# A change to a kernel

A Trainium2 kernel in Tile. Each change is traced through the code before it is run; then its result is given, and at the end why.

## The inputs

From the reference program:

~~~python
kernel_name = 'mk_conv_attn_hybrid_d4_conv_nchw256_a631f3'
~~~

The reference program's inputs, by name, type and shape:

~~~text
x: float32 [2, 256, 32, 32]
L0_conv_Wq: float32 [256, 256]
L0_conv_bq: float32 [256]
L0_conv_Wk: float32 [256, 256]
L0_conv_bk: float32 [256]
L0_conv_Wv: float32 [256, 256]
L0_conv_bv: float32 [256]
L0_conv_Wo: float32 [256, 256]
L0_conv_bo: float32 [256]
L1_conv_gn_w: float32 [256]
L1_conv_gn_b: float32 [256]
L1_conv_w_in: float32 [1536, 256]
L1_conv_w_out: float32 [256, 512]
L1_conv_b_out: float32 [256]
L2_attn_w_qkv: float32 [768, 256]
L2_attn_b_qkv: float32 [768]
L2_attn_rel_pos: float32 [8, 127]
L2_attn_w_out: float32 [256, 256]
L2_attn_b_out: float32 [256]
L2_ffn_Wr: float32 [256, 8]
L2_ffn_br: float32 [8]
L2_ffn_ln_g: float32 [8, 256]
L2_ffn_ln_b: float32 [8, 256]
L2_ffn_W1: float32 [8, 256, 1024]
L2_ffn_b1: float32 [8, 1024]
L2_ffn_W2: float32 [8, 1024, 256]
L2_ffn_b2: float32 [8, 256]
L3_attn_Wt: float32 [256, 32]
L3_attn_Wx: float32 [256, 32]
L3_attn_bh: float32 [32]
L3_attn_Wa: float32 [32, 1]
L3_attn_ba: float32 [1]
L3_ffn_gate_w: float32 [256, 8]
L3_ffn_gate_b: float32 [8]
L3_ffn_W1: float32 [8, 256, 512]
L3_ffn_b1: float32 [8, 512]
L3_ffn_W2: float32 [8, 512, 256]
L3_ffn_b2: float32 [8, 256]
~~~

## The kernel

This version passes the check below. Parts that the changes do not touch are left out, as marked.

~~~python
from contextlib import ExitStack
import numpy as np
import concourse.bacc as bacc
import concourse.bass as bass
import concourse.tile as tile
from concourse import mybir
from concourse._compat import with_exitstack
from concourse.bass_utils import run_bass_kernel_spmd
from concourse.masks import make_identity
F32 = mybir.dt.float32
I32 = mybir.dt.int32
U32 = mybir.dt.uint32
# ... lines 13 to 16 left out
P = 128
B, C, N = 2, 256, 1024
T = B * N
NT = T // P
CC = C // P
CH = 512
NCH = T // CH
WIN = 64
SHIFT = WIN // 2
E = 8
IT = N // P
TILE = 128
GROUPS = {
    (2, 0): range(0, IT), (2, 1): range(IT, NT),
    (3, 0): range(0, IT), (3, 1): range(IT, IT + IT // 2), (3, 2): range(IT + IT // 2, NT),
}
BACK = (2, 1), (3, 1)
FOLLOWS = {(2, 1), (3, 1), (3, 2)}
SLOT_TILES = {IT: 2 * N // TILE + E - 1, IT // 2: N // TILE + E - 1}
NTILES = SLOT_TILES[IT]
LANES = 3
# ... lines 38 to 47 stand in the diff
    def __init__(self, ctx, tc, ins, out):
        self.tc, self.nc, self.ins, self.out = tc, tc.nc, ins, out
        nc = self.nc
        self.const = ctx.enter_context(tc.tile_pool(name="const", bufs=1))
        self.small = ctx.enter_context(tc.tile_pool(name="small", bufs=4))
        self.ident = self.const.tile([P, P], F32, name="ident")
        make_identity(nc, self.ident)
    def load(self, pool, name, view=None, shape=None, engine=None, **kw):
        src = self.ins[name]
        if view is not None:
            src = src.rearrange(view, **kw)
        t = pool.tile(list(shape or src.shape), F32, name=f"sb_{name}")
        (engine or self.nc.sync).dma_start(out=t, in_=src)
        return t
    def load_row(self, pool, name):
        src = self.ins[name]
        t = pool.tile([P, src.shape[0]], F32, name=f"sb_{name}")
        self.nc.scalar.dma_start(out=t, in_=src.partition_broadcast(P))
        return t
    def rsqrt(self, var, eps):
        nc = self.nc
        n = var.shape[1]
# ... lines 70 to 75 left out
    def shared_attention(self, qT, kT, v, v_odd, ctx, done):
        tc, nc = self.tc, self.nc
        S, G, B, LATE = 32, P // 32, N // 32, 8
        DIRECT = (B - LATE) * S
# ... lines 80 to 83 left out
        sb = ctx.enter_context(tc.tile_pool(name="sa_sb", bufs=2))
# ... lines 85 to 87 left out
        names = "least got shift total parts scores weights late sums rec norm"
        least, got, shift, total, parts, scores, weights, late, sums, rec, norm = ({} for _ in names.split())
# ... lines 90 to 114 left out
        def reduce(m):
            h = m % 2
            nc.vector.tensor_reduce(least[m // 2][:, 1, h : h + 1], scores[m][1], AX.X, ALU.min)
            if h == 1:
                got[m // 2] = gather(least.pop(m // 2), 2, "sa_got")
        def spread_least(k):
            t = self.small.tile([S, 2], F32, name="sa_min")
            nc.vector.tensor_reduce(t, got.pop(k), AX.X, ALU.min)
            shift[k] = self.small.tile([P, 2], F32, name="sa_shift")
            for c in range(G):
                nc.sync.dma_start(out=shift[k][S * c : S * (c + 1)], in_=t)
        def weigh(m):
# ... lines 127 to 129 left out
            for r in range(2):
                nc.scalar.activation(
                    scores[m][r], scores[m][r], AF.Exp, bias=shift[m // 2][:, r : r + 1], scale=-1.0,
# ... lines 133 to 151 left out
        def value(m):
# ... lines 153 to 155 left out
            for t in range(B // 4):
                for k in range(2):
                    b = B // 2 * k + B // 4 * j + t
                    at = B * h + b
                    if b < B - LATE:
# ... lines 161 to 166 left out
                    nc.tensor.matmul(
                        sums[i][64 * k : 64 * (k + 1)], lhsT=values, rhs=w,
                        start=(h == 0 and j == 0 and t == 0), stop=(h == 1 and j == 1 and t == B // 4 - 1),
                    )
        def invert(i):
# ... lines 172 to 175 left out
            shape = [S, 4, S]
            nc.gpsimd.tensor_tensor(
                rec[i], self.ident[0:S, 0:S].unsqueeze(1).to_broadcast(shape), broadcast(r, shape), ALU.mult
# ... lines 179 to 212 left out
    def layer0(self, xT):
        tc, nc = self.tc, self.nc
        with ExitStack() as ctx:
# ... lines 216 to 219 left out
            v = big.tile([P, NT, C], F32, name="v")
# ... lines 221 to 223 left out
            ) as psum:
# ... lines 225 to 227 left out
                wo = w.tile([P, 4, C], F32, name="sb_wo")
# ... lines 229 to 243 left out
                st = xp.tile([P, CC * B, 2, 6], F32, name="gn_st")
                mv = xp.tile([P, CC * B, 2], F32, name="gn_mv")
                for c in range(CC):
                    for b in range(B):
                        for k in range(2):
                            at = b * N + k * CH
                            nc.vector.bn_stats(st[:, c * B + b, k, :], xT[:, c, at : at + CH])
                        nc.vector.bn_aggr(mv[:, c * B + b, :], st[:, c * B + b])
# ... lines 252 to 255 left out
                for c in range(CC):
                    for b in range(B):
                        j = c * B + b
# ... lines 259 to 262 left out
                for weight, to in ((wk, kT), (wq, qT)):
                    for o in range(CC):
                        for t in range(NCH):
# ... lines 266 to 273 left out
                            if to is qT:
# ... lines 275 to 287 left out
                for i in range(NT):
                    ps = psum.tile([P, C], F32, name="ps_v", tag="ps_row")
# ... lines 290 to 300 left out
                for t in range(8):
                    ps = psum.tile([P, C], F32, name="ps_v", tag="ps_row")
# ... lines 303 to 309 left out
            zero = big.tile([P, C], F32, name="zero")
            nc.gpsimd.memset(zero, 0.0)
            for slots in self.slots_in:
                for m in range(NTILES):
                    nc.gpsimd.dma_start(out=slots[m * P : (m + 1) * P, :], in_=zero)
            outs = {}
            oT = ctx.enter_context(tc.tile_pool(name="l0_oT", bufs=1))
            def done(i, sums, norm, psum):
                per = C // 32
                t, at = i // per, (i % per) * 32
                if at == 0:
                    outs[t] = oT.tile([P, 4, C], F32, name="oT")
                nc.vector.tensor_tensor(outs[t][:, :, at : at + 32], sums, norm, ALU.mult)
                if at + 32 < C:
                    return
                for o in range(CC):
                    ps = psum.tile([P, C], F32, name="ps_out", tag="ps_t")
# ... lines 327 to 331 left out
                    x = xT[:, o, t * C : (t + 1) * C]
                    nc.vector.scalar_tensor_tensor(x, ps, bo[:, o : o + 1], x, ALU.add, ALU.add)
            self.shared_attention(qT, kT, v, v_odd, ctx, done)
    def pool_stats(self, pool, psum, mv, average, tag="ps_row"):
        nc = self.nc
        n = mv.shape[1]
        out = []
        d = pool.tile([P, n], F32, name="gs_d")
        for step in range(2):
            ps = psum.tile([P, n], F32, name="ps_gs", tag=tag)
            average(ps, mv[:, :, 0] if step == 0 else d)
            got = pool.tile([P, n], F32, name=f"gs_{step}")
            nc.vector.tensor_copy(got, ps)
            out.append(got)
            if step == 0:
                nc.vector.tensor_tensor(d, mv[:, :, 0], got, ALU.subtract)
# ... lines 348 to 356 left out
    def layer1(self, xT, t, mv_t):
        tc, nc = self.tc, self.nc
        HID, S, H, QB = 512, 32, 4, 256
        BLOCKS, SLOTS = N // S, 2 * B * N // 64
        with ExitStack() as ctx:
            w = ctx.enter_context(tc.tile_pool(name="l1_w", bufs=1))
            sb = ctx.enter_context(tc.tile_pool(name="l1_sb", bufs=2))
# ... lines 364 to 368 left out
            nc.gpsimd.memset(whole, 1.0 / C)
# ... lines 370 to 375 left out
            st = w.tile([P, CC * B, 2, 6], F32, name="gn_st")
            mv = w.tile([P, CC * B, 2], F32, name="gn_mv")
            for c in range(CC):
                for b in range(B):
                    for k in range(2):
                        at = b * N + k * CH
                        nc.vector.bn_stats(st[:, c * B + b, k, :], xT[:, c, at : at + CH])
                    nc.vector.bn_aggr(mv[:, c * B + b, :], st[:, c * B + b])
            def average(ps, rows):
                for o in range(CC):
                    for c in range(CC):
                        nc.tensor.matmul(
                            ps[:, o * B : (o + 1) * B], lhsT=whole, rhs=rows[:, c * B : (c + 1) * B],
# ... lines 389 to 392 left out
            shift = w.tile([P, CC * B], F32, name="gn_shift")
            by_image = lambda a: a.rearrange("p (c b) -> p c b", b=B)
            channel = lambda a: broadcast(a, [P, CC, B])
            nc.vector.tensor_tensor(by_image(scale), by_image(scale), channel(gn_w), ALU.mult)
            nc.vector.tensor_tensor(shift, mean, scale, ALU.mult)
            nc.vector.tensor_tensor(by_image(shift), channel(gn_b), by_image(shift), ALU.subtract)
            xn, v, oT, q, k = {}, {}, {}, {}, {}
            def image(b, engine):
                xn[b] = sb.tile([P, CC, N], F32, name="xn", bufs=1)
                for c in range(CC):
                    j = c * B + b
                    to, x = xn[b][:, c, :], xT[:, c, b * N : (b + 1) * N]
                    by, plus = scale[:, j : j + 1], shift[:, j : j + 1]
                    if engine is nc.vector:
                        engine.tensor_scalar(to, x, by, plus, ALU.mult, ALU.add)
                    else:
                        engine.activation(to, x, AF.Identity, bias=plus, scale=by)
            def swap(to):
                for r in range(2):
                    nc.sync.dma_start(out=to[64 * r : 64 * r + 64, 1], in_=to[64 - 64 * r : 128 - 64 * r, 0])
            def keys(b, quad, p, half):
                def job(ps):
# ... lines 415 to 417 left out
                    to = k[b, quad][:, :, p, cols]
# ... lines 419 to 423 left out
                    def take():
                        nc.scalar.copy(to[:, 0], ps)
                        swap(to)
                    return take
                return job
            def queries(b, quad, n):
                def job(ps):
                    to = q[b, quad, n] = sb.tile([P, 2, 2, QB], F32, name="qh", bufs=3)
# ... lines 432 to 439 left out
                    def take():
                        nc.scalar.activation(to[:, 0], ps, AF.Copy, scale=-0.125)
                        swap(to)
# ... lines 443 to 463 left out
            def output(m):
                def job(ps):
# ... lines 466 to 473 left out
                    def take():
                        for o in range(CC):
                            at = b * N + n * QB
                            to = xT[:, o, at : at + QB]
                            pairs = ((to[:, P:], ps[:, o, :P]), (to[:, :P], ps[:, o, P:])) if crossed(m) else (
                                (to, ps[:, o]),
# ... lines 480 to 490 left out
            scores, least, total, shares, spread, sums = {}, {}, {}, {}, {}, {}
# ... lines 492 to 524 left out
            def invert(m):
                rec = self.small.tile([P, 8], F32, name="l1_rec")
                nc.vector.reciprocal(rec, total.pop(m))
                shares[m] = sb.tile([P, 8, S], F32, name="shares")
                shape = [P, 8, S]
                nc.gpsimd.tensor_tensor(
                    shares[m], eye.unsqueeze(1).to_broadcast(shape), broadcast(rec, shape), ALU.mult
                )
            def value(m, k):
                b, quad = m // 8, m // 4 % 2
                if k == 0:
                    sums[m] = banks("ps_o")
                    x = shares.pop(m).rearrange("p n q -> p (n q)")
# ... lines 538 to 540 left out
                x, steps = ring[:, lo : hi + 1 : hi - lo], BLOCKS // 4
                for t in range(steps * k, steps * (k + 1)):
# ... lines 543 to 563 left out
            def tokens(b, n):
                def job(ps):
# ... lines 566 to 571 left out
                    to = t[:, first : first + 2, :].rearrange("p i (c d) -> p i c d", c=CC)
                    ready.extend((first, first + 1))
                    return lambda: nc.scalar.copy(to, ps)
                return job
            def stats():
                i, st = ready.pop(0), self.small.tile([P, 6], F32, name="tok_st")
                nc.vector.bn_stats(st, t[:, i, :])
                nc.vector.bn_aggr(mv_t[:, i, :], st)
            K, Q, V, O, X = keys, queries, values, output, tokens
# ... lines 581 to 598 left out
            ready = []
            image(0, nc.vector)
            with tc.manual_schedule():
# ... lines 602 to 605 left out
                for n in range(SLOTS + 6):
# ... lines 607 to 643 left out
                    if n > SHARE and ready:
                        stats()
                while ready:
                    stats()
    def window_attention(self, t, late):
        tc, nc = self.tc, self.nc
        H, D = 8, 32
        with ExitStack() as ctx:
            w = ctx.enter_context(tc.tile_pool(name="wa_w", bufs=1))
            sb = ctx.enter_context(tc.tile_pool(name="wa_sb", bufs=2))
            psum = lambda name, bufs: ctx.enter_context(tc.tile_pool(name=name, bufs=bufs, space=PSUM))
            p_mm, p_s, p_av = psum("wa_mm", 3), psum("wa_s", 1), psum("wa_av", 1)
            late.misc = lambda shape, name: p_mm.tile(shape, F32, name=name, tag="ps_mm")
# ... lines 657 to 661 left out
            turned = w.tile([P, H, WIN], F32, name="turned")
            bias = w.tile([P, H, WIN], F32, name="bias")
            last = w.tile([P, H, WIN], F32, name="last")
            for r in range(2):
                nc.sync.dma_start(
                    out=turned[WIN * r : WIN * (r + 1)],
                    in_=bass.AP(rel.tensor, rel.offset, [[1, WIN], [2 * WIN - 1, H], [1, WIN]]),
                )
            for o in range(CC):
                nc.vector.tensor_copy(bias[:, o::CC, :], turned[:, 4 * o : 4 * o + 4, ::-1])
# ... lines 672 to 679 left out
            def normed(b):
                u = w.tile([P, IT, C], F32, name="u")
# ... lines 682 to 690 left out
                for half in range(2):
                    for c in range(CC):
                        ps = late.misc([P, 4, P], "ps_tr")
                        for j in range(4):
                            nc.tensor.transpose(ps[:, j, :], u[:, 4 * half + j, c * P : (c + 1) * P], self.ident)
                        to = uT[b][:, c, half * CH : (half + 1) * CH].rearrange("p (k t) -> p k t", t=P)
                        (nc.scalar.copy if c else nc.vector.tensor_copy)(to, ps)
                        yield
            def project(g, part):
# ... lines 700 to 702 left out
                ps = late.misc([P, CH], "ps_qk")
# ... lines 704 to 708 left out
                to = (q if part < CC else k)[g][:, part % CC, :]
                if part < CC:
                    nc.scalar.activation(to, ps, AF.Identity, bias=b_qk[:, part : part + 1])
                else:
                    nc.vector.tensor_scalar(to, ps, b_qk[:, part : part + 1], None, ALU.add)
# ... lines 714 to 742 left out
            def value(i):
                x = uT[i // IT][:, :, i % IT * P : (i % IT + 1) * P]
                v[i] = sb.tile([P, C], F32, name="va", bufs=4)
                ps = late.misc([P, C], "ps_va")
                for c in range(CC):
                    nc.tensor.matmul(
                        ps, lhsT=x[:, c, :], rhs=w_qkv[:, c, 2 * C :], start=(c == 0), stop=(c == CC - 1)
                    )
                nc.vector.tensor_tensor(v[i], ps, b_v, ALU.add)
            def turn(i):
                pT[i] = sb.tile([P, H, P], F32, name="ptT")
                for half in range(2):
                    ps = late.misc([P, H // 2, P], "ps_pt")
# ... lines 756 to 771 left out
            def output(i):
                x = o.pop(i)
                ps = late.misc([P, C], "ps_wo")
# ... lines 775 to 778 left out
                y = sb.tile([P, C], F32, name="y")
# ... lines 780 to 783 left out
            route, other = late.dispatch(2, 0), normed(1)
# ... lines 785 to 806 left out
    def run(self):
        tc, nc, ins = self.tc, self.nc, self.ins
        with ExitStack() as ctx:
            dram = ctx.enter_context(tc.tile_pool(name="slots", bufs=1, space=bass.MemoryType.DRAM))
            self.slots_in, self.slots_out = (
                [dram.tile([NTILES * TILE, C], F32, name=f"slots_{n}{b}") for b in range(B)] for n in ("in", "out")
            )
            with tc.tile_pool(name="xT", bufs=1, side="right") as xp:
                xT = xp.tile([P, CC, T], F32, name="xT")
                for b in range(B):
# ... lines 817 to 822 left out
                t = tok.tile([P, NT, C], F32, name="t")
# ... lines 824 to 826 left out
            late.run(self.window_attention(t, late))
class Late:
    def __init__(self, ctx, stack, t):
# ... lines 830 to 832 left out
        self.w = ctx.enter_context(tc.tile_pool(name="late_w", bufs=1))
        self.early = ctx.enter_context(tc.tile_pool(name="early_sb", bufs=2))
        self.made = {}
        self.u, self.uT, self.logits, self.routes, self.affine, self.kT, self.qb = ({} for _ in range(7))
        tl = lambda name, shape: self.w.tile(shape, F32, name=name)
        self.wr = {l: stack.load(self.w, n, "(c p) e -> p c e", p=P) for l, n in ((2, "wr"), (3, "gate_w"))}
        self.br = {l: stack.load_row(self.w, n) for l, n in ((2, "br"), (3, "gate_b"))}
        self.b2 = {l: stack.load(self.w, f"l{l}_b2") for l in (2, 3)}
        self.ln = stack.load(self.w, "l2_ln")
        iota = lambda t, pattern, base, step: nc.gpsimd.iota(
            t, pattern=pattern, base=base, channel_multiplier=step, allow_small_or_imprecise_dtypes=True
        )
        self.rank, self.number, self.limits = (tl(n, [P, E]) for n in ("rank", "number", "limits"))
        iota(self.number, [[1, E]], 0, 0)
        self.part = tl("part", [P, 1])
        iota(self.rank, [[-1, E]], E, 0)
        iota(self.limits, [[TILE, IT]], 0, 0)
        self.tiles = {}
        for key, tokens in GROUPS.items():
# ... lines 852 to 860 stand in the diff
        nc.gpsimd.memset(self.ones, 1.0)
        nc.gpsimd.affine_select(
            self.before, self.ones, pattern=[[1, P]], compare_op=ALU.is_ge, fill=0.0, base=-1, channel_multiplier=-1
        )
        U, R = 32, 4
        self.proj = {}
        for n in ("wt", "wx"):
            self.proj[n] = self.w.tile([P, CC, R, U], F32, name=f"sb_{n}")
            for r in range(R):
                nc.sync.dma_start(
                    out=self.proj[n][:, :, r, :], in_=self.ins[n].rearrange("(c p) u -> p c u", p=P)
                )
        self.bh, wa = (tl(f"sb_{n}", [P, 1]) for n in ("bh", "wa"))
        for r in range(R):
            for n, to in (("bh", self.bh), ("wa", wa)):
                nc.sync.dma_start(out=to[r * U : (r + 1) * U, :], in_=self.ins[n])
        self.ba = stack.load_row(self.w, "ba")
        G = U // R
        self.pick = tl("pick", [P, G, U])
# ... lines 880 to 886 left out
    def inverse_root(self, var, eps):
        nc, n = self.nc, var.shape[1]
        tl = lambda name, dt=F32: self.early.tile([P, n], dt, name=name)
        x, half, a = tl("ir_x"), tl("ir_half", I32), tl("ir_a")
        y = tl("ir_y", I32)
# ... lines 892 to 900 left out
    def norm(self, dst, src, tiles):
        nc, n = self.nc, len(tiles)
        st, mv = (self.early.tile([P, n, k], F32, name=f"n_{m}{n}") for k, m in ((6, "st"), (2, "mv")))
        for k, i in enumerate(tiles):
# ... lines 905 to 907 left out
        self.scale(dst, src, tiles, mv)
        yield 5.0
    def scale(self, dst, src, tiles, mv):
        nc = self.nc
        rs = self.inverse_root(mv[:, :, 1], 1e-5)
        for k, i in enumerate(tiles):
# ... lines 914 to 916 left out
    def channels(self, key, tiles):
        nc = self.nc
        self.uT[key] = self.early.tile([P, CC, CH], F32, name="uT")
        for c in range(CC):
            ps = self.misc([P, 4, P], "ps_tr")
            for k, i in enumerate(tiles):
                nc.tensor.transpose(ps[:, k, :], self.u[key][:, i, c * P : (c + 1) * P], self.ident)
            nc.vector.tensor_copy(self.uT[key][:, c, :].rearrange("p (k t) -> p k t", t=P), ps)
    def normed(self, key, tokens, half):
        tiles = range(4 * half, 4 * half + 4)
        if half == 0:
            self.u_of(key, len(tokens))
        yield from self.norm(
            lambda i: self.u[key][:, i, :], lambda i: self.t[:, tokens[i], :], tiles
        )
        self.channels(key, tiles)
        yield 4.0
    def u_of(self, key, n):
        self.u[key] = self.early.tile([P, IT, C], F32, name="u", bufs=3)[:, :n, :]
    def gate(self, l, b, half):
        nc, key = self.nc, (l, b)
# ... lines 938 to 940 left out
        shape, lg = [P, 4, E], self.logits[key][:, 4 * half : 4 * half + 4, :]
        ps = self.misc(shape, "ps_router")
# ... lines 943 to 948 left out
        nc.vector.tensor_tensor(lg, ps, self.br[l].unsqueeze(1).to_broadcast(shape), ALU.add)
        yield 3.0
    def dispatch(self, *key, done=0):
        l, b = key
        tokens = GROUPS[key]
        n = len(tokens)
        for half in range(done, n // 4):
            yield from self.gate(l, b, half)
        yield from self.route(key, n)
        u = self.u[key]
        if l == 2:
            yield from self.norm(lambda i: u[:, i, :], lambda i: u[:, i, :], range(n))
        p, shares, slots, rows = self.routes[key]
        nc = self.nc
        before = []
        for i in range(n):
            for slot in slots:
                ins = nc.gpsimd.indirect_dma_start(
                    out=self.stack.slots_in[b % 2],
                    out_offset=bass.IndirectOffsetOnAxis(ap=slot[:, i : i + 1], axis=0),
                    in_=u[:, i, :], in_offset=None,
                ).ins
                for other in before:
                    self.tc.declare_no_dep(ins, other, reason="a slot takes one token")
                before.append(ins)
            yield None if l == 2 else 0.5
        if l == 2:
            yield from self.shift(*key)
    def shift(self, *key):
        nc, t, l, tokens, p = self.nc, self.t, key[0], GROUPS[key], self.routes[key][0]
        for first in range(0, len(tokens), 4):
            ps = self.misc([E, 4, P], "ps_wT")
            for k in range(4):
                nc.tensor.transpose(ps[:, k, :], p[:, first + k, :], self.ident)
            wT = self.early.tile([E, 4, P], F32, name="wT", bufs=1)
            nc.vector.tensor_copy(wT, ps)
            yield
            yield
            for k in range(0, 4, 2):
                ps = self.misc([P, 2, C], "ps_b2")
                for r in range(2):
                    nc.tensor.matmul(ps[:, r, :], lhsT=wT[:, k + r, :], rhs=self.b2[l], start=True, stop=True)
                at = tokens[first + k]
                nc.vector.tensor_tensor(t[:, at : at + 2, :], t[:, at : at + 2, :], ps, ALU.add)
                yield
    def route(self, key, count):
        nc, l, lg = self.nc, key[0], self.logits[key]
        shape, slot_tiles = [P, count, E], SLOT_TILES[count]
        tl = lambda name, s=shape, dt=F32, bufs=1: self.early.tile(s, dt, name=name, bufs=bufs)
# ... lines 998 to 1004 stand in the diff
        yield soon
        yield soon
        nc.scalar.activation(lg, lg, AF.Exp)
        yield soon
        nc.vector.tensor_reduce(one, lg, AX.X, ALU.add)
        nc.vector.reciprocal(one, one)
        nc.vector.tensor_tensor(p, lg, broadcast(one, shape), ALU.mult)
        left = p
        for hot in (h0, h1):
            nc.vector.tensor_reduce(one, left, AX.X, ALU.max)
            nc.vector.tensor_tensor(eq, left, broadcast(one, shape), ALU.is_equal)
            nc.vector.tensor_tensor(eq, eq, over_tokens(self.rank), ALU.mult)
            nc.vector.tensor_reduce(one, eq, AX.X, ALU.max)
            nc.vector.tensor_tensor(hot, over_tokens(self.rank), broadcast(one, shape), ALU.is_equal)
            if hot is h0:
                nc.vector.scalar_tensor_tensor(lg, hot, -2.0, p, ALU.mult, ALU.add)
                left = lg
            yield None if l == 2 else 2.5
# ... lines 1023 to 1025 left out
        inside, counts = tl("rt_inside"), tl("rt_counts")
        for to, ones in ((inside, self.before), (counts, self.ones)):
            ps = self.misc(shape, "ps_counts")
            nc.tensor.matmul(flat(ps), lhsT=ones, rhs=flat(both), start=True, stop=True)
            nc.vector.tensor_copy(to, ps)
        yield soon
        a, k, n = tl("rt_a"), tl("rt_b"), 1
        nc.vector.tensor_copy(a, counts)
        while n < count:
            nc.vector.tensor_copy(k[:, :n], a[:, :n])
            nc.vector.tensor_tensor(k[:, n:], a[:, n:], a[:, : count - n], ALU.add)
            a, k, n = k, a, 2 * n
        total = a[:, count - 1, :]
        over, need = tl("rt_over", [P, E, count]), tl("rt_need", [P, E])
        nc.vector.tensor_tensor(
            over, broadcast(total, [P, E, count]), over_tokens(self.limits[:, :count], [P, E, count]), ALU.is_gt
        )
        nc.vector.tensor_reduce(need, over, AX.X, ALU.add)
        yield soon
        ends, spare, n = tl("rt_ends", [P, E]), tl("rt_spare", [P, E]), 1
        nc.vector.tensor_copy(ends, need)
        while n < E:
            nc.vector.tensor_copy(spare[:, :n], ends[:, :n])
            nc.vector.tensor_tensor(spare[:, n:], ends[:, n:], ends[:, : E - n], ALU.add)
            ends, spare, n = spare, ends, 2 * n
        nc.vector.tensor_tensor(spare, ends, need, ALU.subtract)
        nc.vector.tensor_scalar(spare, spare, float(TILE), None, ALU.mult)
        nc.vector.tensor_tensor(k, a, counts, ALU.subtract)
        nc.vector.tensor_tensor(k, k, inside, ALU.add)
        nc.vector.tensor_tensor(k, k, over_tokens(spare), ALU.add)
        slots, shares = [], []
# ... lines 1057 to 1063 stand in the diff
        whose, index = tl("rt_whose", shape_t), tl("rt_index", [P, slot_tiles])
        nc.vector.tensor_tensor(whose, over_tokens(ends, shape_t), broadcast(self.tiles[slot_tiles, key in BACK][:, :slot_tiles], shape_t), ALU.is_le)
        nc.vector.tensor_reduce(index, whose, AX.X, ALU.add)
        nc.vector.tensor_scalar(index, index, float(E - 1), None, ALU.min)
        if l == 2:
            nc.vector.tensor_tensor(
                whose, over_tokens(self.number, shape_t), broadcast(index, shape_t), ALU.is_equal
            )
        same, latest = tl("rt_same", [P, slot_tiles]), self.latest[l]
        nc.vector.tensor_tensor(
            same[:, LANES:], index[:, LANES:], index[:, : slot_tiles - LANES], ALU.is_equal
        )
        if key in FOLLOWS:
# ... lines 1077 to 1083 stand in the diff
        nc.vector.scalar_tensor_tensor(index, same, float(E * P), index, ALU.mult, ALU.add)
        rows = tl("rt_rows", [P, slot_tiles], U32, 2)
        nc.vector.tensor_copy(rows, index)
        yield soon
        if l == 2:
            picked = tl("rt_picked", shape_t)
            self.affine[key] = tl("rt_affine", [P, 2 * CC, slot_tiles], F32, 2)
            table = self.ln.rearrange("p a c e -> p (a c) e")
            for n in range(2 * CC):
                nc.vector.tensor_tensor(picked, whose, over_tokens(table[:, n, :], shape_t), ALU.mult)
                nc.vector.tensor_reduce(self.affine[key][:, n, :], picked, AX.X, ALU.add)
                yield
        nc.vector.tensor_tensor(p, p, both, ALU.mult)
        if l == 2:
            nc.vector.tensor_reduce(one, p, AX.X, ALU.add)
            nc.vector.reciprocal(one, one)
# ... lines 1100 to 1106 stand in the diff
    def experts(self, *key):
        nc, sb, (l, b) = self.nc, self.sb, key
        packed = [self.ins[f"l{l}_{n}"] for n in ("up", "down")]
        hid = {2: 1024, 3: 512}[l]
        HB = hid // P
        slot_tiles = SLOT_TILES[len(GROUPS[key])]
        rows = self.routes[key][3]
        xs, ys = self.stack.slots_in[b % 2], self.stack.slots_out[b % 2]
        raw, turned, hidden, waiting, back = {}, {}, {}, [], key in BACK
# ... lines 1116 to 1122 stand in the diff
                bounds_check=E * P - 1, oob_is_err=False,
            )
        def inputs(m):
            if m >= slot_tiles:
                return
            raw[m] = sb.tile([P, C], F32, name="xr", bufs=3)
            at = slot_tile(m, slot_tiles, back) * TILE
            nc.sync.dma_start(out=raw[m], in_=xs[at : at + TILE, :])
        def turn(m):
            if m >= slot_tiles:
                return
            x, ps = sb.tile([P, CC, TILE], F32, name="xe"), self.p_x.tile([P, CC, TILE], F32, name="ps_x")
            r = raw.pop(m)
            for c in range(CC):
                nc.tensor.transpose(ps[:, c, :], r[:, c * P : (c + 1) * P], self.ident)
            if l == 2:
                at = self.affine[key][:, :, m : m + 1]
                for c in range(CC):
                    nc.vector.tensor_scalar(
                        x[:, c, :], ps[:, c, :], at[:, c], at[:, CC + c], ALU.mult, ALU.add
                    )
            else:
                nc.vector.tensor_copy(x, ps)
            turned[m] = x
        def activate():
            while waiting:
# ... lines 1149 to 1155 stand in the diff
            ps = self.p_h.tile([P, 4, TILE], F32, name="ps_h")
            for j in range(4):
                at = (4 * k + j) * P
                for c in range(CC):
                    nc.tensor.matmul(
                        ps[:, j, :], lhsT=a[:, c, at : at + P], rhs=x[:, c, :],
                        start=(c == 0), stop=(c == CC - 1),
                    )
            h = sb.tile([P, 4, TILE], F32, name="hb")
            nc.vector.tensor_tensor(h, ps, broadcast(b1[:, 4 * k : 4 * k + 4], [P, 4, TILE]), ALU.add)
            activate()
# ... lines 1167 to 1173 stand in the diff
                    ps, lhsT=h[:, j, :], rhs=w2[:, j, :], start=(j == 0), stop=(j == HB - 1)
                )
            y = sb.tile([P, C], F32, name="y")
            nc.vector.tensor_copy(y, ps)
            at = slot_tile(m, slot_tiles, back) * TILE
            nc.sync.dma_start(out=ys[at : at + TILE, :], in_=y)
        for m in range(3):
            inputs(m)
            fetch(m, 0)
            if m < 2:
                fetch(m, 1)
        yield 0.1
        turn(0)
        for k in range(HB // 4):
            up(0, k)
            if k == 0:
                turn(1)
            yield
        for m in range(slot_tiles):
# ... lines 1193 to 1195 left out
            if m + 1 < slot_tiles:
                for k in range(HB // 4):
# ... lines 1198 to 1205 left out
    def collect(self, *key):
        nc, sb, t, (l, b) = self.nc, self.sb, self.t, key
        tokens, wide = GROUPS[key], key in ((2, 0), (3, 2))
        shares, slots = self.routes[key][1:3]
        n, got = len(tokens), {}
        def place(i):
            if not wide:
                return [sb.tile([P, C], F32, name="got", bufs=8) for _ in slots]
            if i % 2 == 0:
                self.wide = sb.tile([P, 2, CH], F32, name="th", bufs=8)
            return [self.wide[:, i % 2, k * C : (k + 1) * C] for k in range(2)]
        def gather(i):
            got[i] = place(i)
            for y, slot in zip(got[i], slots):
                nc.gpsimd.indirect_dma_start(
                    out=y, out_offset=None, in_=self.stack.slots_out[b % 2],
                    in_offset=bass.IndirectOffsetOnAxis(ap=slot[:, i : i + 1], axis=0),
                )
        def add(i):
            to = t[:, tokens[i], :]
# ... lines 1226 to 1232 stand in the diff
                )
            nc.vector.bn_stats(st[0][:, i % 4, :], to)
            nc.vector.bn_aggr(mv[i // 4][:, i % 4, :], st[0][:, i % 4, :])
        a, st, mv = ("a", b), {}, {}
        scale = lambda half: self.scale(
            lambda i: self.u[a][:, i, :], lambda i: t[:, tokens[i], :], range(4 * half, 4 * half + 4), mv[half]
        )
        channels = lambda half: self.channels(a, range(4 * half, 4 * half + 4))
        if l == 2:
            self.u_of(a, n)
# ... lines 1243 to 1256 stand in the diff
                gather(i)
            yield 8.5
            for i in range(n):
                add(i)
                yield 2.5
                if i == 3:
                    scale(0)
                if i == 5:
                    channels(0)
                if i == 6:
                    self.project(b, 0)
            yield 1.0
        else:
            for i in range(4):
                gather(i)
            yield 15.0
            for i in range(4):
                add(i)
                gather(i + 4)
                yield 2.5
            scale(0)
            yield 5.0
            channels(0)
            yield 4.0
            self.project(b, 0)
            yield 5.0
            for i in range(4, n):
                add(i)
                yield 1.5
        scale(1)
        yield 4.5
        channels(1)
        yield 3.0
        self.project(b, 1)
# ... lines 1291 to 1297 stand in the diff
        nc.vector.tensor_copy(y, ps)
        to = self.stack.out[b].rearrange("(c p) n -> p c n", p=P)
        n = min(P, N - SHIFT - at)
        nc.sync.dma_start(out=to[:, :, at + SHIFT : at + SHIFT + n], in_=y[:, :, :n])
        if n < P:
            nc.sync.dma_start(out=to[:, :, : P - n], in_=y[:, :, n:])
    def project(self, b, half):
        nc, U, R = self.nc, 32, 4
        if half == 0:
            self.qb[b] = self.sb.tile([P, IT, U], F32, name="qb")
            self.kT[b] = self.sb.tile([P, N], F32, name="kT")
        cols = slice(half * CH, (half + 1) * CH)
        for n in ("wx", "wt"):
            ps = self.misc([P, CH], "ps_p")
            for c in range(CC):
                nc.tensor.matmul(
                    ps, lhsT=self.proj[n][:, c].rearrange("p r u -> p (r u)"), rhs=self.uT["a", b][:, c, :],
                    start=(c == 0), stop=(c == CC - 1),
                )
# ... lines 1317 to 1326 left out
    def additive(self, b):
        nc, sb, U, G = self.nc, self.sb, 32, 8
# ... lines 1329 to 1332 left out
        def tanh(s):
            tanhs[s] = []
            for c in range(P // U):
# ... lines 1336 to 1338 left out
                tanhs[s].append(h)
# ... lines 1340 to 1356 left out
        def softmax(tiles):
            cols = slice(tiles[0], tiles[-1] + 1)
            nc.vector.tensor_scalar(m[:, cols], m[:, cols], self.ba, None, ALU.add)
            nc.vector.tensor_scalar(nb[:, cols], m[:, cols], -1.0, self.ba, ALU.mult, ALU.add)
            for i in tiles:
                nc.scalar.activation(
                    p[i], p[i], AF.Exp, bias=nb[:, i : i + 1], accum_out=total[:, i : i + 1]
                )
                jobs.extend([lambda i=i: turn(i), lambda i=i: values(i)])
        def turn(i):
            pT[i] = sb.tile([P, N // P, P], F32, name="ptT", bufs=1)
            x = p.pop(i)
            for g in range(2):
                ps = self.misc([P, 4, P], "ps_pt")
# ... lines 1371 to 1374 left out
        def values(i):
            nc.vector.reciprocal(rec[:, i : i + 1], total[:, i : i + 1])
            av, x = self.misc([P, C], "ps_v"), pT.pop(i)
            for j in range(N // P):
                nc.tensor.matmul(
                    av, lhsT=x[:, j, :], rhs=self.u["a", b][:, j, :], start=(j == 0), stop=(j == N // P - 1)
                )
            to = self.t[:, b * IT + i, :]
            nc.vector.scalar_tensor_tensor(to, av, rec[:, i : i + 1], to, ALU.mult, ALU.add)
            if i == IT // 2 - 1:
                self.issued.add(f"A{b} half")
        batches = {3: range(4), 6: range(4, 7), 7: range(7, 8)}
        ready = None
        for s in range(IT * G + 1):
            if s < IT * G:
                tanh(s)
            if ready is not None:
                softmax(ready)
                ready = None
            if s > 0:
                products(s - 1)
                if s % G == 0:
                    ready = batches.get(s // G - 1)
# ... lines 1398 to 1406 stand in the diff
    def run(self, route):
        psum = lambda name, bufs: self.ctx.enter_context(self.tc.tile_pool(name=name, bufs=bufs, space=PSUM))
        p_m = psum("lt_m", 2)
        self.sb = self.ctx.enter_context(self.tc.tile_pool(name="late_sb", bufs=2))
        self.misc = lambda shape, name: p_m.tile(shape, F32, name=name, tag="ps_m")
        self.p_x, self.p_h, self.p_y, self.p_e = psum("lt_x", 1), psum("lt_h", 2), psum("lt_y", 1), psum("lt_e", 1)
        self.loaded = [
            [self.sb.tile([P, WIDEST[k]], F32, name=f"ew{k}", bufs=LANES) for k in range(2)] for _ in range(LANES)
        ]
        plan = {
# ... lines 1417 to 1440 stand in the diff
        now = min(at.values())
        def merge(until):
            nonlocal now
            while at:
                name = min((n for n in at if self.issued.issuperset(plan[n][1])), key=at.get)
                if at[name] >= until:
                    return
                step, _, _, apart = plan[name]
                now = max(now, at[name])
                wait = next(step, False)
                if wait is False:
                    del at[name]
                    self.issued.add(name)
                else:
                    wait = apart if wait is None else wait
                    at[name] = now + (wait(now) if callable(wait) else wait)
        merge(plan["E21"][2])
        engines = mybir.EngineType
        with self.tc.manual_schedule(engines={engines.PE, engines.Activation, engines.DVE}):
            merge(float("inf"))
@with_exitstack
def stack_kernel(ctx: ExitStack, tc: tile.TileContext, ins, out):
    Stack(ctx, tc, ins, out).run()
def _columns(a):
    return np.asarray(a).reshape(-1, P).T
def _rows(w, *columns):
    rows = np.asarray(w).reshape(E, -1, P, w.shape[-1]).transpose(0, 2, 1, 3).reshape(E * P, -1)
    cols = [np.asarray(v).reshape(E, -1, P).transpose(0, 2, 1).reshape(E * P, -1) for v in columns]
    return np.concatenate([rows, *cols], axis=1)
def _laid_out(i):
    a = {k: np.asarray(v) for k, v in i.items()}
    return {
        "x": a["x"].reshape(B, C, N),
# ... lines 1474 to 1487 left out
        "b_qk": _columns(a["L2_attn_b_qkv"][: 2 * C]),
        "b_v": a["L2_attn_b_qkv"][2 * C :],
# ... lines 1490 to 1509 left out
def kernel(**inputs):
    nc = bacc.Bacc("TRN2", target_bir_lowering=False, num_devices=1)
    arrays, ins = {}, {}
    for name, a in _laid_out(inputs).items():
        a = np.ascontiguousarray(a)
        arrays[f"in_{name}"] = a
        ins[name] = nc.dram_tensor(
            f"in_{name}", a.shape, mybir.dt.from_np(a.dtype), kind="ExternalInput"
        ).ap()
    out = nc.dram_tensor("out", (B, C, N), F32, kind="ExternalOutput").ap()
# ... lines 1520 to 1522 left out
    return r.results[0]["out"].reshape(B, C, 32, 32)
~~~

## The check

Each version is built for the chip and then run in the instruction-level simulator with its race detector on. The run must end, and the outputs must be finite and agree with the reference within bounds. A version can fail by a data race, a semaphore race, a deadlock, NaN or inf, wrong values, a read of memory that it has not written, or a refusal by the build. The simulator fills memory that was never written with NaN and refuses most reads of bytes that still belong to an earlier tile. Tile gives a tile its slot at its first write; tiles of one tag take their slots in the order in which the code first writes them, while other ready work may be reordered; a deadlock over slots is found when the kernel is built.

## Change 1, to the kernel above

~~~diff
--- before.py
+++ after.py
@@ -38,10 +38,8 @@
 MASKED = -1.0e30
 WIDEST = 1024 * CC + 1024 // P, 1024 * CC
 def slot_tile(m, n, back):
-    at = m % LANES * -(-n // LANES) + m // LANES
-    return n - 1 - at if back else at
-def lane(m, back):
-    return LANES - 1 - m % LANES if back else m % LANES
+    run, length = m % LANES, (n - 1 - m % LANES) // LANES + 1
+    return run * -(-n // LANES) + (length - 1 - m // LANES if back else m // LANES)
 def broadcast(ap, shape):
     return ap.unsqueeze(len(shape) - 1).to_broadcast(shape)
 class Stack:
@@ -852,9 +850,10 @@
             n, back = SLOT_TILES[len(tokens)], key in BACK
             if (n, back) in self.tiles:
                 continue
-            run, way = -(-n // LANES), -1 if back else 1
-            self.tiles[n, back] = tl(f"tiles{n}{'back' if back else ''}", [P, run * LANES])
-            iota(self.tiles[n, back], [[way, run], [way * run, LANES]], n - 1 if back else 0, 0)
+            steps, to = -(-n // LANES), tl(f"tiles{n}{'back' if back else ''}", [P, LANES * -(-n // LANES)])
+            for m in range(LANES):
+                iota(to[:, m::LANES], [[-1 if back else 1, steps]], slot_tile(m, n, back), 0)
+            self.tiles[n, back] = to
         self.latest = {l: tl(f"latest{l}", [P, LANES]) for l in (2, 3)}
         iota(self.part, [[0, 1]], 0, 1)
         self.before, self.ones = tl("before", [P, P]), tl("ones", [P, P])
@@ -998,7 +997,7 @@
         over_tokens = lambda a, s=shape: a.unsqueeze(1).to_broadcast(s)
         one = tl("rt_one", [P, count])
         eq, h0, h1 = (tl(f"rt_{n}") for n in ("eq", "h0", "h1"))
-        p = tl("rt_p", bufs=2)
+        p = tl("rt_p", bufs=3)
         nc.vector.tensor_reduce(one, lg, AX.X, ALU.max)
         nc.vector.tensor_tensor(lg, lg, broadcast(one, shape), ALU.subtract)
         soon = None if l == 2 else 1.0
@@ -1057,7 +1056,7 @@
         for n, hot in enumerate((h0, h1)):
             nc.vector.tensor_tensor(lg, hot, k, ALU.mult)
             nc.vector.tensor_reduce(one, lg, AX.X, ALU.add)
-            slots.append(tl(f"rt_slot{n}", [P, count], U32, 2))
+            slots.append(tl(f"rt_slot{n}", [P, count], U32, 3))
             nc.vector.tensor_copy(slots[n], one)
         yield soon
         shape_t = [P, slot_tiles, E]
@@ -1077,7 +1076,7 @@
             nc.vector.tensor_tensor(same[:, :LANES], index[:, :LANES], latest, ALU.is_equal)
         else:
             nc.vector.memset(same[:, :LANES], 0.0)
-        at = {lane(m, key not in BACK): m for m in range(slot_tiles - LANES, slot_tiles)}
+        at = {m % LANES: m for m in range(slot_tiles - LANES, slot_tiles)}
         for m in range(LANES):
             nc.vector.tensor_copy(latest[:, m : m + 1], index[:, at[m] : at[m] + 1])
         nc.vector.tensor_scalar(index, index, float(P), self.part, ALU.mult, ALU.add)
@@ -1100,7 +1099,7 @@
             nc.vector.tensor_tensor(p, p, broadcast(one, shape), ALU.mult)
         for n, hot in enumerate((h0, h1)):
             nc.vector.tensor_tensor(hot, hot, p, ALU.mult)
-            shares.append(tl(f"rt_share{n}", [P, count], F32, 2))
+            shares.append(tl(f"rt_share{n}", [P, count], F32, 3))
             nc.vector.tensor_reduce(shares[n], hot, AX.X, ALU.add)
         self.routes[key] = p, shares, slots, rows
         yield soon
@@ -1116,7 +1115,7 @@
         def fetch(m, k):
             if m >= slot_tiles:
                 return
-            w, width = self.loaded[lane(m, back)][k], packed[k].shape[1]
+            w, width = self.loaded[m % LANES][k], packed[k].shape[1]
             nc.gpsimd.indirect_dma_start(
                 out=w[:, :width], out_offset=None, in_=packed[k],
                 in_offset=bass.IndirectOffsetOnAxis(ap=rows[:, m : m + 1], axis=0),
@@ -1149,7 +1148,7 @@
                 to, x = waiting.pop()
                 nc.scalar.activation(to, x, AF.Gelu)
         def up(m, k):
-            w, x = self.loaded[lane(m, back)][0], turned[m]
+            w, x = self.loaded[m % LANES][0], turned[m]
             a, b1 = w[:, : CC * hid].rearrange("p (c h) -> p c h", c=CC), w[:, CC * hid : CC * hid + HB]
             if k == 0:
                 hidden[m] = sb.tile([P, 8, TILE], F32, name="h")
@@ -1167,7 +1166,7 @@
             waiting.append((hidden[m][:, 4 * k : 4 * k + 4, :], h))
         def down(m):
             h = hidden.pop(m)
-            w2 = self.loaded[lane(m, back)][1][:, : HB * C].rearrange("p (j d) -> p j d", j=HB)
+            w2 = self.loaded[m % LANES][1][:, : HB * C].rearrange("p (j d) -> p j d", j=HB)
             ps = self.p_y.tile([P, C], F32, name="ps_y")
             for j in range(HB):
                 nc.tensor.matmul(
@@ -1226,7 +1225,7 @@
             for y, share in zip(got.pop(i), shares):
                 nc.vector.scalar_tensor_tensor(to, y, share[:, i : i + 1], to, ALU.mult, ALU.add)
             if l == 3:
-                return self.finish(tokens[i])
+                return
             if i % 4 == 0:
                 st[0], mv[i // 4] = (
                     self.early.tile([P, 4, k], F32, name=f"n_{m}4") for k, m in ((6, "st"), (2, "mv"))
@@ -1243,14 +1242,15 @@
         if l == 3:
             for i in range(4):
                 gather(i)
-            yield 9.0 if wide else 16.0
+            yield 9.0 if wide else 18.0
             for i in range(n):
                 add(i)
                 if i + 4 < n:
                     gather(i + 4)
                 yield 2.5
+                self.finish(tokens[i])
                 if i == 3 and n > 4:
-                    yield 9.0
+                    yield 12.0
             return
         if wide:
             for i in range(n):
@@ -1291,7 +1291,7 @@
         yield 4.0
     def finish(self, i):
         nc, b, at = self.nc, i // IT, i % IT * P
-        ps, y = self.misc([P, CC, P], "ps_f"), self.sb.tile([P, C], F32, name="got", bufs=8)
+        ps, y = self.misc([P, CC, P], "ps_f"), self.sb.tile([P, C], F32, name="y_f", bufs=2)
         for c in range(CC):
             nc.tensor.transpose(ps[:, c, :], self.t[:, i, c * P : (c + 1) * P], self.ident)
         y = y.rearrange("p (c n) -> p c n", c=CC)
@@ -1398,9 +1398,12 @@
             yield
             if jobs:
                 jobs.pop(0)()
+        if b + 1 < B:
+            self.issued.add(f"A{b} tanh")
+            yield 9.0
+        softmax(ready)
         self.issued.add(f"A{b} tanh")
-        yield 9.0
-        softmax(ready)
+        yield 4.0
         while jobs:
             jobs.pop(0)()
             yield
@@ -1417,24 +1420,24 @@
             "D20": (route, (), -12, 0.86),
             "E20": (self.experts(2, 0), ("D20",), 0, 2.4),
             "D21": (self.dispatch(2, 1), (), 5, 3.45),
-            "E21": (self.experts(2, 1), ("D21", "E20"), 172, lambda now: 2.43 if now < 205 else 4.8),
+            "E21": (self.experts(2, 1), ("D21", "E20"), 172, lambda now: 2.43 if now < 205 else 4.4),
             "C20": (self.collect(2, 0), ("E20",), 172, 2.0),
             "A0": (self.additive(0), ("C20",), 211, 4.75),
             "N30": (self.gate(3, 0, 0), ("A0 half",), 420, 6.0),
-            "C21": (self.collect(2, 1), ("E21",), 471, 2.0),
-            "A1": (self.additive(1), ("C21", "A0 tanh"), 515, 4.6),
+            "C21": (self.collect(2, 1), ("E21",), 456, 2.0),
+            "A1": (self.additive(1), ("C21", "A0 tanh"), 500, 4.6),
             "D30": (self.dispatch(3, 0, done=1), ("A0", "N30"), 515, 2.0),
-            "E30": (self.experts(3, 0), ("D30",), 582, 4.4),
-            "B30": (self.shift(3, 0), ("D30",), 650, 6.0),
+            "E30": (self.experts(3, 0), ("D30",), 600, 4.4),
+            "B30": (self.shift(3, 0), ("D30",), 660, 6.0),
             "D31": (self.dispatch(3, 1), ("A1 half", "D30"), 725, 2.0),
-            "C30": (self.collect(3, 0), ("E30", "B30"), 790, 2.0),
-            "E31": (self.experts(3, 1), ("D31", "E30", "A1 tanh"), 825, 1.9),
+            "C30": (self.collect(3, 0), ("E30", "B30"), 800, 2.0),
+            "E31": (self.experts(3, 1), ("D31", "E30", "A1 tanh"), 800, 1.9),
             "B31": (self.shift(3, 1), ("D31",), 780, 3.0),
-            "D32": (self.dispatch(3, 2), ("A1", "D31", "C30"), 830, 2.0),
-            "E32": (self.experts(3, 2), ("D32", "E31"), 880, 1.9),
-            "C31": (self.collect(3, 1), ("E31", "B31"), 890, 2.0),
-            "B32": (self.shift(3, 2), ("D32",), 900, 3.0),
-            "C32": (self.collect(3, 2), ("E32", "B32"), 940, 2.0),
+            "D32": (self.dispatch(3, 2), ("A1", "D31"), 800, 2.0),
+            "E32": (self.experts(3, 2), ("D32", "E31"), 860, 1.9),
+            "C31": (self.collect(3, 1), ("E31", "B31", "C30"), 870, 2.0),
+            "B32": (self.shift(3, 2), ("D32",), 885, 3.0),
+            "C32": (self.collect(3, 2), ("E32", "B32"), 920, 2.0),
         }
         self.issued = set()
         at = {name: step[2] for name, step in plan.items()}
~~~

### Trace

1. Hunks in order.
- `slot_tile` is rewritten and `lane` removed.
- The `tiles{n}` tables are filled by three strided iotas into `to[:, m::LANES]`.
- `rt_p`, `rt_slot0/1` and `rt_share0/1` go from 2 to 3 buffers; `rt_rows` stays at 2.
- `at`, which feeds `latest`, is keyed by `m % LANES`. `fetch`, `up` and `down` index `self.loaded[m % LANES]`.
- `add` for layer 3 returns without finishing; `collect` calls `finish` after its `yield 2.5`, and some waits change.
- `finish` takes `y` from a new tag `y_f` (2 buffers) instead of `got` (8).
- `additive` moves the last softmax and the "tanh" mark, with 9.0 kept only for b=0.
- The plan changes times. D32 loses its dependency on C30, and C31 gains one.

2. `slot_tile`, n=23, ceil 8. Lengths are (22)//3+1=8, (21)//3+1=8 and (20)//3+1=7. Forward gives run 0 positions 0..7, run 1 8..15, run 2 16..22. Backward: m=0 gives 7, m=21 gives 0, m=1 gives 15, m=22 gives 8, m=2 gives 16+6=22, m=20 gives 16. For n=15 the lengths are 5, 5, 5 and the positions cover 0..14. Each is a permutation, so every slot tile is read by `inputs` and written by `down` once. `NTILES`=23 bounds the DRAM rows.

3. Do the tables agree? `to` is [128, 24] for n=23, and `to[:, m::3]` has 8 columns, matching pattern `[[±1, 8]]`. Backward bases are 7, 15, 22, so column 3a+m holds base−a: column 20 is 22−6=16 and column 22 is 15−7=8, as in step 2. Column 23 (15 backward, 23 forward) is cut off by `[:, :slot_tiles]`. For n=15 the table is 15 wide with 5 per iota. The operand is an SBUF write on GpSimd with one free dimension and 4-byte elements. It is legal, and all columns are written before `route` reads them.

4. Could a skipped weight load leave the wrong expert in a lane? `same[:, LANES:]` compares index m with m−3, the same lane under m%3. Across groups, for n=23 `at` = {2:20, 0:21, 1:22}, so `latest[:, m]` is the last expert in lane m. For n=15, m=12, 13, 14 give lanes 0, 1, 2. The next group compares its index 0..2 with latest 0..2, which are lanes 0..2. `same` reads `latest` before the copies overwrite it, and the copies read `index` before it is scaled by P. The order E30, E31, E32 is forced by the plan and matches D30, D31, D32. (3,0) is not in `FOLLOWS`, so it reloads after layer 2. The suspicion closes on `at = {m % LANES: m ...}`.

5. The plan, by its own clock. The yields per tile in `experts` are partly left out. The visible loop gives HB//4 for `up`; one more for `down` is assumed here, and it fits the old times (E21 ending near 474 against C21 at 471). Then E21 has about 69 steps: 13 until 205, then 56×4.4=246, ending near 451. C21 runs from 456 for 15+10+5+4+5+6+4.5+3+4=56.5, to about 513. A0 starts near 213 and its 65 yields at 4.75 end near 522, where "A0 tanh" appears. A1 starts there, and its loop ends at 522+299=821. A1's tail is 4.0 plus two jobs at 4.6, ending near 835. E30 runs from 600, 46×4.4=202, to about 803.

6. D32 no longer waits for C30, and (3,2) has b%2=0, so it shares `slots_in[0]` and `slots_out[0]` with (3,0). Is any E30 read of `slots_in[0]` written after D32's scatter? D32 requires A1, hence begins near 835 and scatters after its gate and route. E30's last `inputs` is written before 803. Tile then orders the scatter behind those reads. `declare_no_dep` covers only the scatters of one group.

7. Does E32 overwrite `slots_out[0]` before C30 gathers? C30 starts near 803. Its last `gather(7)` is written in trip i=3, at about 803+18+7.5=829. E32 requires E31, which starts no earlier than 821 and has about 31 steps at 1.9, to 880. The gathers precede the writes, and Tile holds the WAR.

8. Slots under the manual schedule: can D32 need a slot whose last reader comes later? Shares and slots of (3,0) (read in C30), (3,1) and (3,2) may all live, three against 3 buffers. `rt_p` for (3,0) is read by B30, 660 to 708; three buffers suffice again. `rt_rows` has 2: D32 takes the slot of (3,0), whose last reader is E30's fetch, written before 803 and so before D32 begins. The bufs=1 tags that `route` itself takes are used inside one route, and D30, D31, D32 are chained.

9. `wT` has one buffer and is read after yields, so interleaved shifts would block. B30 is 660 to 708. B31 runs from 780, four yields of 3, to 792. B32 starts at 885 or when D32 ends. They do not overlap. `u` has 3 buffers in the order a0, (3,0), a1, (3,1), (3,2). At D31, a0's last read is A0's `values(7)`, near 540. At D32 the (3,0) tile was scattered by D30. It closes.

10. Norm tiles and `uT`, 2 buffers: N30 starts at 420; C21's first statistics come near 471 and its channels near 486. Even if they overlap, each keeps one `n_st4`/`n_mv4`, since `scale(0)` precedes `add(4)`. D30's norm starts after A0 ends near 540, later than C21's 513. No third holder.

11. `got`: C30 places 4 tokens × 2 = 8 tiles. Each `add(i)` frees two before `gather(i + 4)` takes two. Previously `y` also drew from this tag; that is gone. C31 takes 8 only after C30 ends, by the new dependency. C32 is wide and uses `th` after A1.

12. `finish`: after the yield, does every token still get output? The call follows `yield 2.5` inside the loop, so the last trip runs it before the generator ends. Tokens 0..7, 8..11 and 12..15 are all covered. It reads `t`, after `add` and after the B shift the plan demands. The transpose goes to PSUM, VectorE copies to `y`, and SP sends it: legal engines. With two `y_f` buffers the third copy waits for an earlier output DMA, which depends only on its own copy, so no cycle arises.

13. `additive`: after s=64, `ready` is range(7, 8), as `batches.get(7)` gives. The softmax runs once for either b, after `products(63)`. For b=0, A1 can begin before that softmax, as the old order also allowed. A0's pending p[7] is turned near 535, when A1 is on its first tile. The `p` tag already carries four live tiles for the range(4) batch, so p[7] plus A1's first fits. A1's first `pT` comes at s=33, much later than A0's `values(7)`.

14. Space: `y_f` adds 2×1024 B per partition, `rt_p` 256 B, slots and shares 4×32 B, about 2.4 KiB. The total cannot be formed from the printed lines; this stays open.

15. Weighing: the index algebra is consistent, and the buffer counts match the newly overlapping lifetimes. The riskiest new access is D32's scatter into `slots_in[0]` without C30. It closes because D32 still requires "A1", placing it after E30's last `inputs`. What remains is the unsummed space and the left-out yields. The forecast is a pass.

Verdict before the run: it passes the check (chance of passing: 84 in 100).

### Result

The version passed the check. It also gave the right result on a Trainium2 chip.

## Why change 1 passed

A near version deadlocked:

~~~text
DeadlockException: Deadlock detected!
Tile xr_30051 (needed by I-30052, InstDMACopy from kernel.py::1129) is waiting for a slot of tag 'xr' (without tag= or offset=, a tile's tag is its name) of pool 'late_sb' (bufs=3); all of that tag's slots are held by xr_29860, xr_29939, xr_30000.
Tile got_29881 (needed by I-29884, InstTensorCopy from kernel.py::1298) is waiting for a slot of tag 'got' (without tag= or offset=, a tile's tag is its name) of pool 'late_sb' (bufs=8); all of that tag's slots are held by got_29708, got_29709, got_29716, got_29717, got_29724, got_29725, got_29800, got_29801.
[cut]
~~~

From that version to this one:

~~~diff
--- before.py
+++ after.py
@@ -1292,5 +1292,5 @@
     def finish(self, i):
         nc, b, at = self.nc, i // IT, i % IT * P
-        ps, y = self.misc([P, CC, P], "ps_f"), self.sb.tile([P, C], F32, name="got", bufs=8)
+        ps, y = self.misc([P, CC, P], "ps_f"), self.sb.tile([P, C], F32, name="y_f", bufs=2)
         for c in range(CC):
             nc.tensor.transpose(ps[:, c, :], self.t[:, i, c * P : (c + 1) * P], self.ident)
~~~

The fragile place is `finish` in the non-wide `collect` for layer 3. Four `gather(i)` calls take all 8 `got` tiles. In trip 0, `add(0)` frees two, `gather(i + 4)` takes both, and only after `yield 2.5` does `self.finish(tokens[i])` run.

If `y` were a ninth `got`, the next slot could come only from `add(1)`. VectorE is in the set given to `manual_schedule`, and `add(1)` is written behind the VectorE copy in `finish`, so that copy would wait on an instruction queued behind it.

The near version's message shows this. `got_29881`, needed by an InstTensorCopy, waits while eight tiles are held. The numbering fits six of tokens 1 to 3 plus the pair `got_29800`, `got_29801` of token 4 (likely; the message does not name tokens). The `xr_30051` wait is likely downstream of it.

The only differing line gives `y` the tag `y_f` with `bufs=2`. Its slots are freed by output DMAs that depend on earlier copies alone, so the cycle is gone. Before the change, `add` returned `self.finish(tokens[i])` before `gather(i + 4)`, so `y` took a slot just freed. The deciding rule, slots held until their last reader with VectorE in written order, comes from the code and the message. The message is a build-time finding, so that version gives no program to run.

The trace in hindsight. The forecast was right. Steps 11 and 12 decided it: `y` no longer draws on `got`, and `y_f` waits only on an earlier output DMA. Neither says that the moved call made the old tag fatal: after `gather(i + 4)` all 8 slots are held. Step 15 ranked the scatter of D32 as the riskiest access and missed this one.

Step 5 rested on left-out yields, and steps 6, 7, 8, 9, 10 and 13 used its clock; step 13 also guessed at the capacity of the `p` tag. Step 14 left the space total open; the build settles that it fits. The simulator pass and the correct chip result settle the other doubts for this schedule only.

To carry over. When a call that takes a tile moves past another allocation of the same tag under a manual schedule, count the slots held at that point and check that the instruction freeing the next one is not written later on the waiting engine.
